# A change to a kernel

A Trainium2 kernel in raw Bass for eight cores. Each change is traced through the code before it is run; then its result is given, and at the end why.

## The inputs

From the reference program:

~~~python
kernel_name = 'mk_seq_preln_d2_jaxref_r8_130f69'
~~~

The reference program's inputs, by name, type and shape, before any split over the cores:

~~~text
L0_attn_x: float32 [2, 1024, 256]
L0_attn_wq: float32 [256, 256]
L0_attn_wk: float32 [256, 256]
L0_attn_wv: float32 [256, 256]
L0_attn_wo: float32 [256, 256]
L0_ffn_w1: float32 [682, 256]
L0_ffn_w3: float32 [682, 256]
L0_ffn_w2: float32 [256, 682]
L1_attn_Wq: float32 [256, 2048]
L1_attn_Wk: float32 [256, 512]
L1_attn_Wv: float32 [256, 512]
L1_attn_Wo: float32 [2048, 256]
L1_attn_bo: float32 [256]
L1_ffn_U: float32 [8, 256, 64]
L1_ffn_V: float32 [8, 64, 256]
L1_ffn_W1: float32 [256, 256]
L1_ffn_b1: float32 [256]
L1_ffn_W2: float32 [256, 8]
L1_ffn_b2: float32 [8]
~~~

## The kernel

This version passes the check below. Parts that the changes do not touch are left out, as marked.

~~~python
import concourse.bass as bass
from concourse import mybir
from contextlib import ExitStack
FP32 = mybir.dt.float32
FP32R = mybir.dt.float32r
BF16 = mybir.dt.bfloat16
ALU = mybir.AluOpType
ACT = mybir.ActivationFunctionType
AXIS = mybir.AxisListType
P = 128
BATCH, SEQ, DM = 2, 1024, 256
CORES = 8
SHARE = CORES // BATCH
TT = SEQ // P
NB = SEQ // P
OWN = SEQ // SHARE
OT = OWN // P
OB = P // SHARE
KC = DM // P
H0, HD0 = 16, 16
H1, G1, HD1 = 32, 8, 64
REP = H1 // G1
HID = int(2 * DM * 4 / 3)
HC = -(-HID // P)
EXPERTS, RANK = 8, 64
ER = EXPERTS * RANK // P
AUX = 6
# ... lines 28 to 30 left out
    def __init__(self, engine, semaphore, base=0):
        self.engine, self.semaphore, self.n, self.base = engine, semaphore, 0, base
# ... lines 33 to 36 left out
def row_norm(nc, ctx, name, tensors, x, tiles, xh, xl):
    rows = dict(zip(("stats", "mean_var", "var_eps", "std", "rstd"), tensors), xh=xh, xl=xl)
    for n in ("measured", "std_ready", "rstd_ready", "rows_ready", "turned", "high_ready", "low_ready"):
        rows[n] = ctx.enter_context(nc.semaphore(f"{name}_{n}"))
    per = min(4, tiles)
    return dict(rows, x=x, tiles=tiles, per=per, groups=tiles // per,
                slices=[slice(at, at + per) for at in range(0, tiles, per)])
def measure_rows(nc, dve, rows, t):
    group = t // rows["per"]
    tiles, mean_var = rows["slices"][group], rows["mean_var"]
    last = nc.vector.bn_stats(rows["stats"][:, t, :], rows["x"][:, t, :])
# ... lines 48 to 53 left out
        last = nc.vector.bn_aggr(mean_var[:, n, :], rows["stats"][:, n, :])
# ... lines 55 to 58 left out
def root_rows(nc, act, rows, group):
    tiles = rows["slices"][group]
    act.wait_ge(rows["measured"], 3 * group + 3)
    nc.scalar.activation(rows["std"][:, tiles], rows["var_eps"][:, tiles], ACT.Sqrt).then_inc(rows["std_ready"], 1)
def invert_rows(nc, dve, rows, group):
    tiles = rows["slices"][group]
    dve.wait_ge(rows["std_ready"], group + 1)
    nc.vector.reciprocal(rows["rstd"][:, tiles], rows["std"][:, tiles]).then_inc(rows["rstd_ready"], 1)
def normalise_rows(nc, dve, rows, group, xn):
    dve.wait_ge(rows["rstd_ready"], group + 1)
    for n, t in enumerate(range(rows["tiles"])[rows["slices"][group]]):
        last = nc.vector.tensor_scalar(xn[:, n, :], rows["x"][:, t, :], rows["mean_var"][:, t, 0:1],
                                       rows["rstd"][:, t:t + 1], ALU.subtract, ALU.mult)
    last.then_inc(rows["rows_ready"], 1)
def turn_rows(nc, pe, rows, group, xn, ident, banks):
    pe.wait_ge(rows["rows_ready"], group + 1)
# ... lines 75 to 77 left out
    last.then_inc(rows["turned"], 1)
def group_columns(rows, group):
    return slice(rows["per"] * P * group, rows["per"] * P * (group + 1))
def high_rows(nc, act, rows, group, banks):
    act.wait_ge(rows["turned"], group + 1)
    for c in range(KC):
        last = nc.scalar.activation(rows["xh"][:, c, group_columns(rows, group)], banks[:, c, 0:rows["per"] * P], ACT.Copy)
    last.then_inc(rows["high_ready"], 1)
def low_rows(nc, dve, rows, group, banks):
    cols = group_columns(rows, group)
    dve.wait_ge(rows["high_ready"], group + 1)
    for c in range(KC):
        last = nc.vector.tensor_tensor(rows["xl"][:, c, cols], banks[:, c, 0:rows["per"] * P], rows["xh"][:, c, cols],
                                       ALU.subtract)
    last.then_inc(rows["low_ready"], 1)
def split_weight(nc, pool, loaded, high_done, split, nth, raw, high, low):
    pool.wait_ge(loaded, 16)
    nc.gpsimd.tensor_copy(high, raw).then_inc(high_done, 1)
    pool.wait_ge(high_done, nth)
    nc.gpsimd.tensor_tensor(low, raw, high, ALU.subtract).then_inc(split, 1)
def three_pass(nc, out, pairs, low_wait=None):
    terms = [(a, bh) for (ah, al), (bh, bl) in pairs for a in (ah, al)]
    first_low = len(terms)
    terms += [(ah, bl) for (ah, al), (bh, bl) in pairs]
    for n, (a, b) in enumerate(terms):
        if n == first_low and low_wait:
            low_wait()
        last = nc.tensor.matmul(out, a, b, start=(n == 0), stop=(n == len(terms) - 1))
    return last
def layer0_attention(nc, rows, next_rows, x_dram, ident, masks_dram, psum, weight_parts, wq0, wk0, wv0, wo0, wo_sb, ternary, scales):
# ... lines 108 to 110 left out
    with ExitStack() as ctx:
        sb = lambda n, s, d=FP32: ctx.enter_context(nc.sbuf_tensor(f"a0_{n}", s, d))
        sem = lambda n: ctx.enter_context(nc.semaphore(f"a0_{n}"))
# ... lines 114 to 116 left out
        QUAD = 4
# ... lines 118 to 130 left out
        raw = [sb(f"raw{n}", [P, HC * DM]) for n in range(2)]
# ... lines 132 to 141 left out
        (ones_ready, summed, sign_steps, signs_done, edges_set) = map(sem, (
# ... lines 143 to 150 left out
        xh, xl = rows["xh"], rows["xl"]
# ... lines 152 to 159 left out
        (split_done, product, high_ready, low_done, values_copied, w_high, wo_in, masks_in, made, masks_made, cleared,
         zero_set, queries_zeroed, keys_zeroed) = map(sem, ("split", "product", "high_ready", "low_done", "values_copied", "w_high", "wo_in", "masks_in", "made",
                               "masks_made", "cleared", "zero_set", "queries_zeroed", "keys_zeroed"))
        def fetch(sp):
            for n, arrived in enumerate(x_in):
                tiles = slice(PIECE * n, PIECE * n + PIECE)
                sp.dma_start(rows["x"][:, tiles, :], x_dram[:, tiles, :]).then_inc(arrived, 16)
# ... lines 167 to 184 left out
        def prepare(pool):
# ... lines 186 to 199 left out
            for n, to in enumerate((mask_q, mask_k)):
                nc.gpsimd.tensor_copy(to[:, :], out_sb[:, n * P:n * P + P]).then_inc(masks_made, 1)
# ... lines 202 to 222 left out
        PROJ_BANKS, EARLY = 5, 10
        NORM_BANKS = [psum[:, 6:8, :], psum[:, 3:5, :]]
# ... lines 225 to 227 left out
        turned, copied, projected, added = map(sem, ("turned", "copied", "projected", "added"))
        (max_rows, values_ready, small_filled, small_free, scores_ready, exps_done, pvs_done, outs_copied,
         neg_ready, high_done, recip_done) = map(sem, (
# ... lines 231 to 239 left out
        SEGS = []
# ... lines 241 to 258 left out
        MAX_STEPS, TURN_STEP = 30, 32
        OUT_STEPS = (7, 12)
        ABS_STEPS, SCALE_STEPS = (1, 6, 24), (8, 14, 32)
        FIRST = [(n, "max", n, 0) for n in range(len(SEGS))] + [(len(SEGS), "turn", 0, 0)]
# ... lines 263 to 269 left out
        for quad in range(QUADS):
            steps = [[] for _ in STEPS]
            if quad + 1 < QUADS:
                own = [sum(many * (q1 - q0 + P) for _, _, many, q0, q1 in STEPS[:t + 1]) for t in range(MAX_STEPS)]
# ... lines 274 to 297 left out
        with nc.Block() as block:
            @block.sync
            def _(sp):
# ... lines 301 to 311 left out
                def put_max(quad):
                    sp.wait_ge(small_free, number["turn", 0, quad] + 1)
                    for row, part in ((MAX_ROW, max_high), (MAX_ROW + 1, max_low)):
                        sp.dma_start(q3[quad % 2][row:row + 1, :, :].rearrange("o h n -> o (h n)").bitcast(FP32),
                                     part[:, :].bitcast(FP32)).then_inc(max_rows, 16)
                def store(c, half):
                    cols = slice(512 * half, 512 * half + 512)
                    for w in range(2):
                        sp.wait_ge(low_done, PROJECTIONS.index((w, c, half)) + 1)
                        for part, tile in enumerate(dst[w]):
                            sp.dma_start(scratch[w][part, c, :, cols], tile[:, c, cols]).then_inc(stored[c][half], 16)
# ... lines 323 to 335 left out
                def load_ternary(n):
                    sp.dma_start(raw[n % 2][:, :], ternary[n][0].rearrange("p a b -> p (a b)")).then_inc(raw_in[n % 2], 16)
# ... lines 338 to 351 left out
            def _(pool):
# ... lines 353 to 368 left out
            def _(dve):
# ... lines 370 to 373 left out
                def take_signs(bank, n):
# ... lines 375 to 382 left out
                    signs = ternary[n][1]
# ... lines 384 to 386 left out
                    nc.vector.scalar_tensor_tensor(signs, raw[n % 2][:, :], half_scale[:, n:n + 1], signs.bitcast(FP32), ALU.is_gt,
                                                   ALU.subtract).then_inc(signs_done, 1)
                def small(n, kind, arg, quad):
                    bank = psum[:, small_bank(n), :]
# ... lines 391 to 408 left out
                    elif kind == "turn":
                        if quad > 0:
                            dve.wait_ge(max_rows, quad * 32)
                        nc.vector.tensor_copy(max_high[:, :], bank[0:QUAD * NB, 0:P]).then_inc(high_done, 1)
                        dve.wait_ge(high_done, quad + 1)
                        nc.vector.tensor_tensor(max_low[:, :], bank[0:QUAD * NB, 0:P], max_high[:, :],
                                                ALU.subtract).then_inc(small_free, 1)
                    else:
                        view = bank.rearrange("p (b h d) -> p b h d", b=4, h=QUAD)
                        nc.vector.reciprocal(recip[:, :, :], view[:, :, :, HD0]).then_inc(recip_done, 1)
                        dve.wait_ge(recip_done, 2 * quad + arg + 1)
                        slot, at = quad // PER_SLOT, QUAD * HD0 * (quad % PER_SLOT)
                        to = qh_flat[:, slot * SEQ + 512 * arg:slot * SEQ + 512 * arg + 512]
                        to = to.rearrange("p (b c) -> p b c", b=4)[:, :, at:at + QUAD * HD0]
# ... lines 423 to 426 left out
                def project(n):
# ... lines 428 to 432 left out
                    dve.wait_ge(high_ready, n + 1)
                    nc.vector.tensor_tensor(low[at].bitcast(FP32R), psum[:, n % PROJ_BANKS, :], high[at],
                                            ALU.subtract).then_inc(low_done, 1)
# ... lines 436 to 472 left out
            def _(act):
# ... lines 474 to 491 left out
                for n, (w, c, t) in enumerate(PROJECTIONS):
# ... lines 493 to 498 left out
                    else:
                        part = dst[w][0][:, c, 512 * t:512 * t + 512]
                        nc.scalar.activation(part.bitcast(FP32R), psum[:, n % PROJ_BANKS, :], ACT.Copy)\
                            .then_inc(high_ready, 1)
# ... lines 503 to 517 left out
                for t in range(TT):
                    if t == 1:
                        take_out_half(1)
                    act.wait_ge(turned, t + 1)
# ... lines 522 to 529 left out
            def _(pe):
                def small(n, kind, arg, quad):
                    bank = psum[:, small_bank(n), :]
                    if n >= RING:
                        pe.wait_ge(small_free, n + 1 - RING)
                    if kind == "max":
                        qb, h0, many, s, width = SEGS[arg]
                        if n == 0:
                            pe.wait_ge(masks_made, 2)
                            pe.wait_ge(rows["low_ready"], 2)
# ... lines 540 to 543 left out
                        for h in range(h0, h0 + many):
                            to = bank[:, (h - h0) * width:(h - h0) * width + width]
# ... lines 546 to 565 left out
                def scores(quad, t):
# ... lines 567 to 571 left out
                    for h in range(h0, h0 + many):
                        to = score_bank(n, many, q1 - q0)[:, h - h0, :]
# ... lines 574 to 591 left out
                def project(n):
# ... lines 593 to 595 left out
                    pe.wait_ge(rows["low_ready"], 1 + (t if w < 2 else t // 4))
# ... lines 597 to 603 left out
                    if n == 3:
                        pe.wait_ge(rows["low_ready"], 2)
                    bank = psum[:, n % PROJ_BANKS, :]
# ... lines 607 to 609 left out
                    else:
                        bank, cols = bank[:, 0:DM], slice(t * P, (t + 1) * P)
                        pairs = [((xh[:, k, cols], xl[:, k, cols]), (wh[w][:, k, :], wl[w][:, k, :])) for k in range(KC)]
                    three_pass(nc, bank, pairs).then_inc(product, 1)
# ... lines 614 to 639 left out
                def turn(t):
# ... lines 641 to 643 left out
                    for c in range(KC):
                        last = nc.tensor.transpose(psum[:, t % 2, c * P:c * P + P], qh[:, c, t * P:t * P + P],
                                                   ident[:, :])
                    last.then_inc(turned, 1)
                pe.wait_ge(wo_in, 16)
                turn(0)
                for t in range(TT):
# ... lines 651 to 655 left out
                    for c in range(KC):
                        last = nc.tensor.matmul(psum[:, 2 + t % 2, 0:DM], turned_sb[:, t % 2, c * P:c * P + P],
                                                wo_sb[:, c, :], start=(c == 0), stop=(c == KC - 1))
                    last.then_inc(projected, 1)
                    if t == 0:
                        small(*LAST_OUTS[1])
# ... lines 662 to 668 stand in the diff
        sem = lambda n: ctx.enter_context(nc.semaphore(f"f0_{n}"))
        xh, xl = rows["xh"], rows["xl"]
        scale_out = scales[:, 3:4]
        xn = sb("xn", [P, TT // 2, DM])
        gate = sb("gate", [P, 2, 512])
        zeros = sb("zeros", [P, P], FP32R)
        hidden_h, hidden_l = sb("hidden_h", [P, HC, 512], FP32R), sb("hidden_l", [P, HC, 512], FP32R)
        zeros_set = sem("zeros_set")
        (scale_ready, up_ready, gates_done, products_done, high_done, hidden_done, downs_done, out_ready,
         added) = map(sem, ("scale_ready", "up_ready", "gates_done", "products_done",
# ... lines 679 to 682 left out
        NORM_BANKS = psum[:, 6:8, :]
        NORM_ROOT, NORM_TURN = 2, 5
        SECOND_TURN = 1
        with nc.Block() as block:
            @block.sync
            def _(sp):
                fetch_more(sp)
                store_more(sp)
            @block.gpsimd
            def _(pool):
                prepare_more(pool)
            @block.vector
            def _(dve):
# ... lines 696 to 698 left out
                nc.vector.tensor_tensor(scale_out, scales[:, 1:2], scales[:, 2:3], ALU.mult).then_inc(scale_ready, 1)
# ... lines 700 to 710 left out
                for i in range(BLOCKS):
                    for c in range(HC):
# ... lines 713 to 724 left out
                        if i == 0 and c == SECOND_TURN:
                            low_rows(nc, dve, rows, 1, NORM_BANKS)
                        if i + 1 == BLOCKS and c == NORM_ROOT:
                            invert_rows(nc, dve, next_rows, 0)
                            normalise_rows(nc, dve, next_rows, 0, xn)
                        if i + 1 == BLOCKS and c == NORM_TURN:
                            low_rows(nc, dve, next_rows, 0, NORM_BANKS)
            @block.scalar
            def _(act):
                root_rows(nc, act, rows, 1)
                for i in range(BLOCKS):
                    for c in range(HC):
                        n = i * HC + c
                        act.wait_ge(up_ready, 2 * n + 1)
                        nc.scalar.activation(gate[:, c % 2, :], psum[:, UP[0] + c % 2, :], ACT.Silu,
                                             scale=scales[:, 0:1]).then_inc(gates_done, 1)
                        act.wait_ge(products_done, n + 1)
                        if i > 0:
                            if c + 1 < HC:
                                act.wait_ge(downs_done, (HC - 1) * (i - 1) + c + 1)
                            else:
                                act.wait_ge(out_ready, 4 * i)
# ... lines 747 to 757 stand in the diff
                    n = i * HC + c
                    if n >= 2:
                        if w == 0:
                            pe.wait_ge(gates_done, n - 1)
                        else:
                            pe.wait_ge(hidden_done, n - 1)
                    terms = [(k, part) for k in range(KC) for part in (xh, xl)]
                    for m, (k, part) in enumerate(terms):
                        last = nc.tensor.matmul(psum[:, UP[w] + c % 2, :], signs[w][:, k, c * P:c * P + P],
                                                part[:, k, i * 512:i * 512 + 512], start=(m == 0),
                                                stop=(m == len(terms) - 1))
                    last.then_inc(up_ready, 1)
                def down(i, c):
                    pe.wait_ge(hidden_done, i * HC + c + 1)
                    if c == 0:
# ... lines 773 to 775 left out
                        for t in range(0, 4, 2):
                            both = signs[2][:, 0:2, :].rearrange("p c n -> p (c n)")
                            nc.tensor.matmul(out_pair(t), zeros[:, :], both, start=True, stop=False)
                    for t in range(4):
                        for n, part in enumerate((hidden_h, hidden_l)):
                            last = nc.tensor.matmul(out_bank(t), part[:, c, t * P:t * P + P], signs[2][:, c, :], start=False,
# ... lines 782 to 786 left out
                for i in range(BLOCKS):
                    for c in range(HC):
                        n = i * HC + c
                        if n == SECOND_TURN + 1:
                            turn_rows(nc, pe, rows, 1, xn, ident, NORM_BANKS)
                        if i > 0 and c == 0:
                            pe.wait_ge(rows["low_ready"], 2)
                        up(i, c, 0)
                        if n >= 2:
                            down((n - 2) // HC, (n - 2) % HC)
                        up(i, c, 1)
                        if i + 1 == BLOCKS and c == NORM_TURN:
# ... lines 799 to 805 stand in the diff
    CHUNKS = [(0,), (1,), (2,), (3,), (4, 5), (6, 7)]
    NS = len(CHUNKS)
    STEPS = G1 * NS
    chunk_of = {kb: c for c, chunk in enumerate(CHUNKS) for kb in chunk}
    at_block = [REP * sum(width(b) for b in range(kb)) for kb in range(NB + 1)]
    blocks_upto = lambda c: CHUNKS[c][-1] + 1
    with ExitStack() as ctx:
# ... lines 813 to 818 stand in the diff
        values = sb("values", [P, NB, G1 * HD1])
        HOME = [slice(HD1 * a, HD1 * a + HD1) for a in range(2)]
        AWAY = HOME[::-1]
        probs = [arena[:, at_block[NB] * n:at_block[NB] * (n + 1)] for n in range(2)]
        straight, swapped = sb("straight", [P, 2, 512]), sb("swapped", [P, 2, 512])
        high = {kind: sb(f"{kind}_high", [P, 512], FP32R) for kind in "qk"}
        low = {kind: sb(f"{kind}_low", [P, 512], FP32R) for kind in "qk"}
        TURN = 32
        turned, recip = sb("turned", [P, 2 * OWN]), sb("recip", [P, 2 * OWN // TURN])
        table_loaded = sb("table_loaded", [P, 1])
        context = [sb(f"context{n}", [P, 2, OWN]) for n in range(2)]
        ones = sb("ones", [P, HD1])
        spare = lambda n: arena[:, at_block[NB] + TT * DM + 512 * n:at_block[NB] + TT * DM + 512 * (n + 1)]
        early_parts = {("k", 0, 1): (spare(0), spare(1)), ("q", 1): (spare(2), spare(3))}
        aux_in, key_aux_in, zeros_in = map(sem, ("aux_in", "key_aux_in", "zeros_in"))
        wo_in = [sem(f"wo_in{n}") for n in range(2)]
        def load_wo(sp, g):
            sp.dma_start(wo_sb[:, g % 2, :, :], wo1[g, :, :, :]).then_inc(wo_in[g % 2], 16)
        def load_aux(sp, g):
            at = AWAY[g % 2].start
            sp.dma_start(queries[g % 2][at:at + AUX, 1, :, :, :].bitcast(FP32).rearrange("r p a n -> r (p a n)"),
                         aux[AUX * g:AUX * g + AUX, :]).then_inc(aux_in, 16)
        taken, biased, completed = map(sem, ("taken", "biased", "completed"))
        expert_in = [sem(f"expert_in{n}") for n in range(len(expert_weights))]
        def fetch(sp):
            key_rows = aux[G1 * AUX:G1 * AUX + HD1, :]
            for n in range(2):
                for a in range(2):
                    sp.dma_start(keys_la[n][a][AWAY[a], :].bitcast(FP32), key_rows).then_inc(key_aux_in, 16)
                sp.dma_start(queries[n][AWAY[n].start + AUX:AWAY[n].stop, 1, :, :, :].bitcast(FP32)
                             .rearrange("r p a n -> r (p a n)"), key_rows[AUX:HD1, :]).then_inc(zeros_in, 16)
                load_aux(sp, n)
        (value_filled, values_done, item_filled, scores_ready, tanhs_done, exps_done, masks_done,
         mixes_done, adds_done, recip_done, context_done, wo_added, rotated, roped, summed, high_done, split_done,
         placed, setup) = map(sem, (
# ... lines 854 to 875 left out
        FIRST = [("k", 0, 0), ("q", 0), ("k", 0, 1), ("q", 1)]
# ... lines 877 to 899 left out
        def chunk(s):
            c = CHUNKS[s % NS]
            return probs[(s // NS) % 2][:, at_block[c[0]]:at_block[c[-1] + 1]]
        def table(it, t):
            if it[0] == "k":
                return t[:, 512 * it[2]:512 * it[2] + 512]
            own_cols = t[:, :].rearrange("p (b r) -> p b r", r=P)[:, :, 0:OB]
# ... lines 907 to 911 left out
        def place_keys(sp, pair, half):
# ... lines 913 to 918 left out
            move = lambda to, of: sp.dma_start(to.bitcast(FP32), of.bitcast(FP32)).then_inc(keys_in[half], 16)
# ... lines 920 to 929 left out
        def copy_keys(act):
# ... lines 931 to 933 left out
            for a in range(2):
                nc.scalar.activation(keys_hh[0][a][HOME[a], 0:512], hi[HOME[a], :], ACT.Copy).then_inc(placed, 1)
            act.wait_ge(split_done, r + 1)
            for a in range(2):
                nc.scalar.activation(keys_la[0][a][HOME[a], 0:512], lo[HOME[a], :], ACT.Copy).then_inc(placed, 1)
# ... lines 939 to 954 left out
        def copy_queries(act):
# ... lines 956 to 958 left out
            for part in range(2):
                nc.scalar.activation(queries[0][HOME[0], part, :, 0, :], hi[HOME[0], :, :], ACT.Copy).then_inc(placed, 1)
            act.wait_ge(split_done, r + 1)
            nc.scalar.activation(queries[0][HOME[1], 0, :, 1, :], lo[HOME[1], :, :], ACT.Copy).then_inc(placed, 1)
        with nc.Block() as block:
            @block.sync
            def _(sp):
# ... lines 966 to 968 left out
                for t in range(TT):
# ... lines 970 to 972 left out
                    sp.dma_start(own[own_rows, t // SHARE, :], x[0:OB, t, :]).then_inc(taken, 16)
# ... lines 974 to 977 left out
                for g in range(G1):
# ... lines 979 to 981 left out
                    if g == 3:
                        sp.wait_ge(taken, 16 * TT)
                        sp.wait_ge(rows["rows_ready"], 2)
                        for (raw, of, _), arrived in zip(expert_weights, expert_in):
                            sp.dma_start(raw, of).then_inc(arrived, 16)
# ... lines 987 to 992 left out
            def _(pool):
# ... lines 994 to 1000 left out
                for s in range(STEPS):
                    for kb in CHUNKS[s % NS]:
                        pool.wait_ge(exps_done, s + 1)
                        part = prob(s, kb).rearrange("k p a n -> k (p a) n")[:, :, 0:OB]
# ... lines 1005 to 1018 left out
            def _(act):
                def tanh(s):
# ... lines 1021 to 1028 left out
                    if len(CHUNKS[c]) == 1:
                        n = 2 * width(CHUNKS[c][0])
                        scores = psum[:, SLOT(s) // 512:SLOT(s) // 512 + 2, 0:n]
                        to = chunk(s).rearrange("k (b n) -> k b n", b=2)
                    else:
                        to = chunk(s)
                        scores = flat[:, SLOT(s):SLOT(s) + to.shape[1]]
                    nc.scalar.activation(to, scores, ACT.Tanh, scale=1.0 / (30.0 * HD1 ** 0.5)).then_inc(tanhs_done, 1)
                root_rows(nc, act, rows, 1)
# ... lines 1038 to 1043 stand in the diff
                        copy_keys(act)
                    if t == TT // 2 + 1:
                        copy_queries(act)
                    if t == TT - 1:
                        tanh(0)
                    act.wait_ge(value_filled, t + 1)
                    nc.scalar.activation(values[:, t, :], psum[:, VALUE_BANK(t), :], ACT.Copy).then_inc(values_done, 1)
                for s in range(ROUNDS):
                    if s + 1 < STEPS:
                        tanh(s + 1)
                    if s < STEPS:
                        act.wait_ge(tanhs_done, s + 1)
                        nc.scalar.activation(chunk(s), chunk(s), ACT.Exp, scale=30.0).then_inc(exps_done, 1)
                    if 0 <= s - SPLIT_FROM < len(splits):
                        n, k = splits[s - SPLIT_FROM]
                        raw, _, (hi, _) = expert_weights[n]
                        if k == 0:
                            act.wait_ge(expert_in[n], 16)
                        nc.scalar.activation(hi[:, k, :], raw[:, k, :], ACT.Copy).then_inc(expert_high, 1)
                root_rows(nc, act, next_rows, 0)
            @block.vector
            def _(dve):
                def rotate(it):
# ... lines 1067 to 1070 left out
                    bank = psum[:, item_bank(n), :]
# ... lines 1072 to 1075 left out
                def split(it):
                    r, kind = nth_rope[it], it[0]
                    mine = [i for i in ropes if i[0] == kind]
# ... lines 1079 to 1089 left out
                    elif kind == "k" and before >= 2:
                        _, pair, half = mine[before - 1] if before > 2 else mine[0]
# ... lines 1092 to 1097 left out
                    nc.vector.tensor_tensor(lo.bitcast(FP32R), straight[:, r % 2, :], hi.bitcast(FP32),
                                            ALU.subtract).then_inc(split_done, 1)
                def add_up(s):
                    g, c = divmod(s, NS)
                    for kb in CHUNKS[c]:
# ... lines 1103 to 1110 left out
                        to = prob(s, 0)[:, :, :, OB * kb:OWN]
                        to, of = (v.rearrange("k p a n -> k (p a) n") for v in (to, prob(s, kb)))
                        nc.vector.tensor_tensor(to, to, of, ALU.add).then_inc(adds_done, 1)
                def normalise(g, t=None):
# ... lines 1115 to 1118 left out
                    wide = cols.stop - cols.start
                    at = 2 * cols.start
                    mine, columns = turned[:, at:at + 2 * wide], recip[:, at // TURN:(at + 2 * wide) // TURN]
# ... lines 1122 to 1124 left out
                    nc.vector.transpose(mine, psum[:, item_bank(n), 0:2 * wide]).then_inc(recip_done, 1)
                    dve.wait_ge(recip_done, done + 1)
                    nc.vector.reciprocal(columns, mine.rearrange("p (b c) -> p b c", c=TURN)[:, :, 0]).then_inc(recip_done, 1)
# ... lines 1128 to 1137 left out
                def add_output(g, t=None):
# ... lines 1139 to 1146 left out
                    nc.vector.tensor_tensor(own[:, tiles, :], share, own[:, tiles, :], ALU.add).then_inc(wo_added, 1)
# ... lines 1148 to 1169 left out
                for t in range(OT):
                    nc.vector.tensor_tensor(own[:, t, :], own[:, t, :], bias[:, :], ALU.add).then_inc(biased, 1)
# ... lines 1172 to 1181 left out
                            normalise(*it[1:])
                        else:
                            add_output(*it[1:])
                for t in range(OT):
                    dve.wait_ge(wo_added, LAST + t + 1)
                    measure_rows(nc, dve, next_rows, t)
# ... lines 1188 to 1194 stand in the diff
                    if n >= 2 and it not in late_banks:
                        pe.wait_ge(*freed(n - 2))
# ... lines 1197 to 1206 stand in the diff
                        last = three_pass(nc, bank, [((wk_parts[0][:, k, m], wk_parts[1][:, k, m]),
                                                      (xh[:, k, cols], xl[:, k, cols])) for k in range(KC)])
                    elif kind == "den":
                        g = it[1]
                        if g == 0:
# ... lines 1212 to 1215 left out
                        wide = P if it in late_banks else OWN
                        to = bank[:, 0:2 * wide].rearrange("d (p n) -> d p n", p=2)
                        late_blocks = range(LATE_BLOCK, NB) if it in late_banks else []
                        blocks = [kb for kb in late_blocks if OB * kb < first + wide] + [0]
                        for kb in blocks:
                            if kb == 0:
                                pe.wait_ge(adds_done, ADDS * g + (ADDS if g < LAST else LATE_BLOCK - 1))
                            at = max(first, OB * kb)
                            for a in range(2):
                                of = prob(NS * g, kb)[:, :, a, at - OB * kb:first + wide - OB * kb]
                                last = nc.tensor.matmul(to[HOME[a], :, at - first:wide], ones[:, :], of,
# ... lines 1227 to 1243 left out
                def scores(s):
# ... lines 1245 to 1256 left out
                    for kb in CHUNKS[c]:
# ... lines 1258 to 1260 left out
                        if len(CHUNKS[c]) == 1:
                            parts = [(flat[:, at + 512 * p:at + 512 * p + 2 * n], q[:, :, p, :, :]) for p in range(2)]
                        else:
                            parts = [(flat[:, at:at + REP * n], q.rearrange("r w p a n -> r w (p a) n"))]
# ... lines 1265 to 1272 left out
                def mix(s):
# ... lines 1274 to 1279 left out
                    for kb in CHUNKS[c]:
                        for a in range(2):
                            out = psum[HD1 * a:HD1 * a + HD1, OUT(g), :].rearrange("d (p n) -> d p n", p=2)
                            last = nc.tensor.matmul(out[:, :, OB * kb:OWN], values[:, kb, HD1 * g:HD1 * g + HD1],
                                                    prob(s, kb)[:, :, a, :], start=(kb == 0), stop=(kb == NB - 1))
                    last.then_inc(mixes_done, 1)
                def value(t):
# ... lines 1287 to 1289 left out
                    three_pass(nc, psum[:, VALUE_BANK(t), :], [((xh[:, k, cols], xl[:, k, cols]), (wv_parts[0][:, k, :], wv_parts[1][:, k, :]))
                                                       for k in range(KC)]).then_inc(value_filled, 1)
                k0, q0, k1, q1 = FIRST
                item(k0)
                for t in range(TT // 2 - 1):
# ... lines 1295 to 1302 stand in the diff
                    value(t)
                pe.wait_ge(values_done, TT // 2)
                pe.wait_ge(key_aux_in, 64)
                pe.wait_ge(zeros_in, 32)
                scores(0)
# ... lines 1308 to 1317 left out
def expert_ffn(nc, rows, ident, psum, w1_parts, gate_sb, v_parts, u, select_sb, out):
    x = rows["x"]
    with ExitStack() as ctx:
        sb = lambda n, s, d=FP32: ctx.enter_context(nc.sbuf_tensor(f"f1_{n}", s, d))
        sem = lambda n: ctx.enter_context(nc.semaphore(f"f1_{n}"))
        xh, xl = rows["xh"], rows["xl"]
# ... lines 1324 to 1333 left out
        (v_seq, hidden_ready, hidden_done, vx_ready, vx_copied, logits_ready, shifted, exps_done,
         turned, alpha_split, shares_done, spread, mixed_done, out_ready, added, stored) = map(sem, (
# ... lines 1336 to 1340 left out
        NORM_BANKS = psum[:, 6:8, :]
        with nc.Block() as block:
            @block.sync
            def _(sp):
# ... lines 1345 to 1350 left out
            def _(dve):
# ... lines 1352 to 1365 left out
                nc.vector.tensor_tensor(logits[:, :, :], logits[:, :, :],
                                        top[:, :].unsqueeze(2).broadcast_to([P, OT, EXPERTS]),
                                        ALU.subtract).then_inc(shifted, 1)
                dve.wait_ge(turned, 1)
                dve.wait_ge(v_seq, SETUP)
                v.link(nc.vector.tensor_copy(alpha_h[0:EXPERTS, :], psum[0:EXPERTS, 7, 0:OWN]))
                nc.vector.tensor_tensor(alpha_l[0:EXPERTS, :], psum[0:EXPERTS, 7, 0:OWN], alpha_h[0:EXPERTS, :],
                                        ALU.subtract).then_inc(alpha_split, 1)
# ... lines 1374 to 1389 left out
            def _(act):
                high_rows(nc, act, rows, 0, NORM_BANKS)
                def copy_vx(c):
                    act.wait_ge(vx_ready, c + 1)
                    nc.scalar.activation(vx[:, c, :], psum[:, 2 + c, 0:OWN], ACT.Copy).then_inc(vx_copied, 1)
# ... lines 1395 to 1400 left out
            def _(pe):
# ... lines 1402 to 1404 left out
                pe.wait_ge(rows["high_ready"], 1)
# ... lines 1406 to 1409 left out
                pe.wait_ge(rows["low_ready"], 1)
# ... lines 1411 to 1448 left out
                last.then_inc(turned, 1)
# ... lines 1450 to 1459 left out
def constants(share):
    import numpy as np
    def parts(v):
        out, rest = [], np.asarray(v, np.float64)
        for _ in range(3):
# ... lines 1465 to 1477 left out
    aux = np.zeros((G1, AUX, REP, OWN), np.float32)
    for h in range(H1):
        for n, part in enumerate(parts(slopes[h] * own_position) + parts(slopes[h] * np.ones(OWN))):
# ... lines 1481 to 1495 left out
def build(nc, a, out):
    with ExitStack() as ctx:
        sb = lambda n, s, d=FP32: ctx.enter_context(nc.sbuf_tensor(n, s, d))
        psum = ctx.enter_context(nc.psum_tensor("psum", [P, 8, 512], FP32))
        own = sb("own", [P, OT, DM])
        ident = sb("ident", [P, P])
        x = sb("rows", [P, TT, DM])
        queries = [sb(f"queries{n}", [P, 2, 2, 2, OWN], FP32R) for n in range(2)]
        keys_la_all = sb("keys_la", [P, 2, 2, SEQ], FP32R)
        keys_la = [[keys_la_all[:, n, half, :] for half in range(2)] for n in range(2)]
        signs_flat = [queries[n][:, :, :, :, :].rearrange("r w p a n -> r (w p a n)")[:, 0:HC * DM] for n in range(2)]
        signs_flat.append(keys_la_all[:, :, :, :].rearrange("r n a s -> r (n a s)")[:, 0:HC * DM])
        scales = sb("scales", [P, 4])
        ternary = [(a[n], flat) for n, flat in zip(("w1", "w3", "w2"), signs_flat)]
        signs = [signs_flat[0].rearrange("p (k n) -> p k n", k=KC), signs_flat[1].rearrange("p (k n) -> p k n", k=KC),
# ... lines 1511 to 1513 left out
        xh, xl = sb("xh", [P, KC, SEQ], FP32R), sb("xl", [P, KC, SEQ], FP32R)
        norms = [row_norm(nc, ctx, f"norm{n}", stats, x, TT, xh, xl) for n in range(3)]
        norms.append(row_norm(nc, ctx, "norm3", stats, own, OT, xh[:, :, 0:OWN], xl[:, :, 0:OWN]))
        weight_parts = [queries[n][:, :, :, :, :].rearrange("r w p a n -> r (w p a n)") for n in range(2)]
        layer0_attention(nc, norms[0], norms[1], a["x"], ident, (a["mask_q"], a["mask_k"]), psum, weight_parts, a["wq0"], a["wk0"], a["wv0"],
                         a["wo0"], own[:, :, :], ternary, scales)
# ... lines 1520 to 1537 stand in the diff
            aux_dram = nc.dram_tensor("aux_scratch", [AUX_ROWS, SEQ], FP32).ap()
            gate_sb = (lsb("gate_b1", [P, KC])[:, :], lsb("gate_w2", [P, KC, EXPERTS])[:, :, :],
                       lsb("gate_b2", [P, EXPERTS])[:, :])
# ... lines 1541 to 1548 stand in the diff
                for raw, of, _, arrived in todo:
                    sp.dma_start(raw, of).then_inc(arrived, 16)
# ... lines 1551 to 1585 stand in the diff
                        for n in range(2)]
            v_parts = [t.rearrange("p (k n) -> p k n", k=KC) for t in keys_la[0]]
            select = keys_hh[0][1][:, 0:ER * P].rearrange("p (c n) -> p c n", c=ER)
            raw_at = lambda at, k, n: x_flat[:, at:at + k * n].rearrange("p (k n) -> p k n", k=k)
# ... lines 1590 to 1596 stand in the diff
    import numpy as np
    import concourse.bacc as bacc
    from concourse.bass_utils import run_bass_kernel_spmd
    def rows(w):
        w = np.ascontiguousarray(w)
        return np.ascontiguousarray(w.reshape(-1, P, w.shape[1]).transpose(1, 0, 2))
    i = {k: np.asarray(v) for k, v in inputs.items()}
    shared = {
# ... lines 1605 to 1609 left out
        "wq1": rows(i["L1_attn_Wq"]), "wk1": rows(i["L1_attn_Wk"]), "wv1": rows(i["L1_attn_Wv"]),
        "wo1": np.ascontiguousarray(i["L1_attn_Wo"].reshape(G1, 2, P, DM).transpose(0, 2, 1, 3)),
# ... lines 1612 to 1618 left out
    for core in range(CORES):
# ... lines 1620 to 1628 left out
    for core in range(CORES):
# ... lines 1630 to 1632 left out
~~~

## The check

Each version is built for the chip and then run in the instruction-level simulator with its race detector on. The run must end, and the outputs must be finite and agree with the reference within bounds. A version can fail by a data race, a semaphore race, a deadlock, NaN or inf, wrong values, a read of memory that it has not written, or a refusal by the build. The simulator fills memory that was never written with NaN and refuses most reads of bytes that still belong to an earlier tile. The race detector takes semaphore waits and drains, with what follows from them, as order. Queue order serves between TensorE's matmuls and transposes, except in the row-tile case below; on another engine it does not order a compute instruction's write after an earlier compute instruction's read, whatever the distance. It also counts as data races, when nothing orders them, two engines on one PSUM bank and 32-partition quadrant, reads included; two matmuls from different row tiles of one tiling mode into one bank and quadrant; and two Pool instructions in which different Q7 cores both read or both write the same 16 partitions, the cores being counted from each operand's start partition. A wait on an engine's compute instruction covers its earlier compute instructions. Most reads of SBUF or PSUM bytes last written under another tensor's name are refused, padding included.

## Change 1, to the kernel above

~~~diff
--- before.py
+++ after.py
@@ -662,7 +662,7 @@
                     if t == FIRST_NORM + 2:
                         turn_rows(nc, pe, next_rows, 0, next_xn, ident, NORM_BANKS[0])
                 keep_warm(WARM // 2)
-def ternary_ffn(nc, rows, next_rows, ident, psum, signs, scales, out_bank, out_pair, fetch_more, store_more, prepare_more, round_more):
+def ternary_ffn(nc, rows, next_rows, ident, psum, signs, scales, out_bank, out_pair, fetch_more, store_more, prepare_more, keep_own):
     x = rows["x"]
     with ExitStack() as ctx:
         sb = lambda n, s, d=FP32: ctx.enter_context(nc.sbuf_tensor(f"f0_{n}", s, d))
@@ -747,11 +747,11 @@
                         nc.scalar.activation(hidden_h[:, c, :], psum[:, UP[1] + c % 2, :], ACT.Copy).then_inc(high_done, 1)
                         if n == SECOND_TURN:
                             high_rows(nc, act, rows, 1, NORM_BANKS)
-                        round_more(act, n)
                         if i + 1 == BLOCKS and c == NORM_ROOT:
                             root_rows(nc, act, next_rows, 0)
                         if i + 1 == BLOCKS and c == NORM_TURN:
                             high_rows(nc, act, next_rows, 0, NORM_BANKS)
+                            keep_own(act, 0, NORM_BANKS)
             @block.tensor
             def _(pe):
                 def up(i, c, w):
@@ -799,7 +799,7 @@
                             turn_rows(nc, pe, next_rows, 0, xn, ident, NORM_BANKS)
                 down(BLOCKS - 1, HC - 2)
                 down(BLOCKS - 1, HC - 1)
-def layer1_attention(nc, rows, next_rows, own, ident, psum, arena, queries, keys_hh, keys_la, wv_parts, wk_parts, wq_parts, wo1, bias, aux, scales, out_bank,
+def layer1_attention(nc, rows, next_rows, own, ident, psum, arena, queries, keys_hh, keys_la, wv_parts, wk_parts, query_side, wo1, bias, aux, scales, out_bank,
                      keep, cos_sb, sin_sb, expert_weights):
     x = rows["x"]
     width = lambda kb: OWN - OB * kb
@@ -813,6 +813,7 @@
         sb = lambda n, s, d=FP32: ctx.enter_context(nc.sbuf_tensor(f"a1_{n}", s, d))
         sem = lambda n: ctx.enter_context(nc.semaphore(f"a1_{n}"))
         xh, xl = rows["xh"], rows["xl"]
+        wq_sb, own_t, own_kept, keep_own = query_side
         xn = arena[:, at_block[NB]:at_block[NB] + TT // 2 * DM].rearrange("p (t d) -> p t d", t=TT // 2)
         NORM_BANKS = psum[:, 4:6, :]
         wo_sb = sb("wo", [P, 2, 2, DM])
@@ -1038,6 +1039,7 @@
                 for t in range(TT):
                     if t == TT // 2 - 1:
                         high_rows(nc, act, rows, 1, NORM_BANKS)
+                        keep_own(act, 1, NORM_BANKS)
                         act.wait_ge(rows["std_ready"], 2)
                         nc.scalar.activation(table_loaded[:, :], rows["std"][:, 0:1], ACT.Tanh)
                     if t == TT // 2:
@@ -1188,7 +1190,6 @@
                 invert_rows(nc, dve, next_rows, 0)
             @block.tensor
             def _(pe):
-                own_cols = lambda part, k: part[:, k, :].rearrange("p (b r) -> p b r", r=P)[:, :, 0:OB]
                 def item(it):
                     n, kind = number[it], it[0]
                     bank = psum[:, item_bank(n), :]
@@ -1197,10 +1198,9 @@
                     if kind == "q":
                         for p in range(2):
                             m = slice((2 * it[1] + p) * P, (2 * it[1] + p) * P + P)
-                            low_wait = (lambda: pe.wait_ge(rows["low_ready"], 2)) if it == FIRST[1] and p == 0 else None
-                            last = three_pass(nc, bank[:, p * OWN:p * OWN + OWN],
-                                              [((wq_parts[0][:, k, m], wq_parts[1][:, k, m]),
-                                                (own_cols(xh, k), own_cols(xl, k))) for k in range(KC)], low_wait)
+                            for k in range(KC):
+                                last = nc.tensor.matmul(bank[:, p * OWN:p * OWN + OWN], wq_sb[:, k, m], own_t[:, k, :],
+                                                        start=(k == 0), stop=(k == KC - 1))
                     elif kind == "k":
                         m = slice(it[1] * P, it[1] * P + P)
                         cols = slice(512 * it[2], 512 * it[2] + 512)
@@ -1295,8 +1295,9 @@
                     value(t)
                 turn_rows(nc, pe, rows, 1, xn, ident, NORM_BANKS)
                 value(TT // 2 - 1)
-                pe.wait_ge(rows["high_ready"], 2)
+                pe.wait_ge(own_kept, 2 * KC)
                 item(q0)
+                pe.wait_ge(rows["low_ready"], 2)
                 item(k1)
                 item(q1)
                 for t in range(TT // 2, TT - 1):
@@ -1520,18 +1521,17 @@
         with ExitStack() as layer1:
             lsb = lambda n, s, d=FP32: layer1.enter_context(nc.sbuf_tensor(n, s, d))
             lsem = lambda n: layer1.enter_context(nc.semaphore(n))
-            wq_parts = [lsb(f"wq_{n}", [P, KC, H1 * HD1], FP32R) for n in "hl"]
+            wq_sb, own_t = lsb("wq", [P, KC, H1 * HD1]), lsb("own_t", [P, KC, OWN])
             wk_parts = [lsb(f"wk_{n}", [P, KC, G1 * HD1], FP32R) for n in "hl"]
             keys_hh = [[lsb(f"keys_hh{n}{half}", [P, SEQ], FP32R) for half in range(2)] for n in range(2)]
             arena = lsb("arena", [P, 2 * REP * sum(OWN - OB * kb for kb in range(NB))])
             def view(t, at, columns):
                 return t[:, KC * at:KC * (at + columns)].rearrange("p (k n) -> p k n", k=KC)
-            wide, broad = H1 * HD1, G1 * HD1
+            broad = G1 * HD1
             wv_parts = [view(t, 0, broad) for t in keys_hh[1]]
             todo = [(view(arena, 0, broad), a["wv1"], wv_parts, lsem("wv_loaded")),
-                    (view(arena, broad, broad), a["wk1"], [t[:, :, :] for t in wk_parts], lsem("wk_loaded")),
-                    (view(arena, 2 * broad, wide), a["wq1"], [t[:, :, :] for t in wq_parts], lsem("wq_loaded"))]
-            aux_at = KC * (2 * broad + wide)
+                    (view(arena, broad, broad), a["wk1"], [t[:, :, :] for t in wk_parts], lsem("wk_loaded"))]
+            aux_at = KC * 2 * broad
             AUX_ROWS = G1 * AUX + HD1
             aux_raw = arena[0:AUX_ROWS, aux_at:aux_at + SEQ]
             aux_r = keys_hh[0][0][0:AUX_ROWS, :]
@@ -1541,8 +1541,8 @@
             gate_dram = a["e_b1"], a["e_w2"], a["e_b2"].partition_broadcast(P)
             cos_sb, sin_sb = lsb("cos", [P, SEQ]), lsb("sin", [P, SEQ])
             keep, bias = lsb("keep_sb", [P, OB]), lsb("bias", [P, DM])
-            last_high, w_high, w_split, aux_loaded, aux_rounded, aux_stored, tables = map(lsem, (
-                "last_high", "w_high", "w_split", "aux_loaded", "aux_rounded", "aux_stored", "tables"))
+            w_high, w_split, aux_loaded, aux_rounded, aux_stored, tables, own_kept = map(lsem, (
+                "w_high", "w_split", "aux_loaded", "aux_rounded", "aux_stored", "tables", "own_kept"))
             def fetch_more(sp):
                 sp.dma_start(aux_raw[0:G1 * AUX, :], a["aux"]).then_inc(aux_loaded, 16)
                 sp.dma_start(aux_raw[G1 * AUX:AUX_ROWS, :], a["key_aux"]).then_inc(aux_loaded, 16)
@@ -1551,35 +1551,28 @@
                 for to, of in ((cos_sb, a["cosines"]), (sin_sb, a["sines"]), (keep, a["keep"]),
                                (bias, a["bo1"].partition_broadcast(P))):
                     sp.dma_start(to[:, :], of).then_inc(tables, 16)
+                sp.dma_start(wq_sb[:, :, :], a["wq1"]).then_inc(tables, 16)
                 for to, of in zip(gate_sb, gate_dram):
                     sp.dma_start(to, of).then_inc(tables, 16)
             def store_more(sp):
                 sp.wait_ge(aux_rounded, 1)
                 sp.dma_start(aux_dram, aux_r.bitcast(FP32)).then_inc(aux_stored, 16)
                 sp.wait_ge(aux_stored, 16)
-                sp.wait_ge(tables, 112)
-            last_raw, _, last_parts, last_in = todo[-1]
-            PIECES, FIRST_PIECE = 4, 4
-            piece = lambda t, n: t[:, :, wide // PIECES * n:wide // PIECES * (n + 1)]
-            def round_more(act, chunk):
-                n = chunk - FIRST_PIECE
-                if n == 0:
-                    act.wait_ge(last_in, 16)
-                if 0 <= n < PIECES:
-                    nc.scalar.activation(piece(last_parts[0], n), piece(last_raw, n), ACT.Copy).then_inc(last_high, 1)
+                sp.wait_ge(tables, 128)
             def prepare_more(pool):
                 pool.wait_ge(aux_loaded, 32)
                 nc.gpsimd.tensor_copy(aux_r, aux_raw).then_inc(aux_rounded, 1)
-                for n, (raw, _, parts, arrived) in enumerate(todo[:-1]):
+                for n, (raw, _, parts, arrived) in enumerate(todo):
                     split_weight(nc, pool, arrived, w_high, w_split, n + 1, raw, *parts)
-                pool.wait_ge(last_in, 16)
-                for n in range(PIECES):
-                    pool.wait_ge(last_high, n + 1)
-                    nc.gpsimd.tensor_tensor(piece(last_parts[1], n), piece(last_raw, n), piece(last_parts[0], n), ALU.subtract)\
-                        .then_inc(w_split, 1)
             out_pair = lambda t: psum[:, 4 + t // 2, 0:2 * DM]
             out_bank = lambda t: out_pair(t)[:, DM * (t % 2):DM * (t % 2) + DM]
-            ternary_ffn(nc, norms[1], norms[2], ident, psum, signs, scales, out_bank, out_pair, fetch_more, store_more, prepare_more, round_more)
+            def keep_own(act, group, banks):
+                half = OWN // 2
+                for k in range(KC):
+                    mine = banks[:, k, :].rearrange("p (b r) -> p b r", r=P)[:, :, 0:OB]
+                    to = own_t[:, k, half * group:half * group + half].rearrange("p (b r) -> p b r", r=OB)
+                    nc.scalar.activation(to, mine, ACT.Copy).then_inc(own_kept, 1)
+            ternary_ffn(nc, norms[1], norms[2], ident, psum, signs, scales, out_bank, out_pair, fetch_more, store_more, prepare_more, keep_own)
             x_flat = x[:, :, :].rearrange("p t d -> p (t d)")
             ranks = ER * P
             w1_parts = [keys_hh[0][0][:, n * KC * DM:(n + 1) * KC * DM].rearrange("p (k n) -> p k n", k=KC)
@@ -1590,7 +1583,7 @@
             expert_weights = [(raw_at(0, KC, DM), a["e_w1"], w1_parts),
                               (raw_at(KC * DM, KC, ranks), a["e_vt"], v_parts),
                               (raw_at(KC * (DM + ranks), ER, P), a["select"], (select, None))]
-            layer1_attention(nc, norms[2], norms[3], own, ident, psum, arena, queries, keys_hh, keys_la, wv_parts, wk_parts, wq_parts,
+            layer1_attention(nc, norms[2], norms[3], own, ident, psum, arena, queries, keys_hh, keys_la, wv_parts, wk_parts, (wq_sb, own_t, own_kept, keep_own),
                              a["wo1"], bias, aux_dram, scales, out_bank, keep, cos_sb, sin_sb, expert_weights)
             expert_ffn(nc, norms[3], ident, psum, w1_parts, gate_sb, v_parts, a["e_u"], select, out)
 def kernel(**inputs):
~~~

### Trace

1. Hunks in order.
 - `ternary_ffn` signature: `round_more` becomes `keep_own`.
 - ScalarE loop in `ternary_ffn`: `round_more(act, n)` goes; after `high_rows(nc, act, next_rows, 0, NORM_BANKS)` comes `keep_own(act, 0, NORM_BANKS)`, on `psum[:, 6:8, :]`.
 - `layer1_attention` signature: `wq_parts` becomes `query_side`, unpacked to `wq_sb, own_t, own_kept, keep_own`.
 - ScalarE in layer 1, t == 3: `keep_own(act, 1, NORM_BANKS)` on `psum[:, 4:6, :]`.
 - TensorE: `own_cols` goes; "q" items become plain FP32 matmuls of `wq_sb` and `own_t`.
 - TensorE order: wait `own_kept` 2*KC before `item(q0)`, wait `low_ready` 2 after it.
 - Build: buffers `wq` and `own_t`, `todo` loses wq, `aux_at` shifts, `last_high` goes, `own_kept` arrives, `tables` target 112 to 128, the split of wq is removed, `keep_own` defined.

2. Shapes of `keep_own`. OWN = 1024/4 = 256, half = 128, OB = 32. `banks[:, k, :]` is 512 columns; with r = 128 it is 4 blocks, `0:OB` leaves [128, 4, 32]. The target `own_t[:, k, 128*group : 128*group+128]` with r = 32 is [128, 4, 32]. For group 0, k = 0 and 1 fill columns 0..127; group 1 fills 128..255. All of `own_t` is written before use, in FP32, by ScalarE from PSUM to SBUF, a legal path. Shapes agree.

3. Do the matmuls fit? `wq_sb[:, k, m]` is [128, 128], `own_t[:, k, :]` is [128, 256], and the output is 256 columns at p*256 inside one bank. Both operands are FP32 tensors in SBUF. For p = 0 the flags are start at k = 0, stop at k = 1; then p = 1 starts at k = 0. That start clears the written-bits of the bank, but the p = 0 group is already complete, so nothing accumulates there afterwards. The values stand.

4. Loading of `wq_sb`. `fetch_more` issues `sp.dma_start(wq_sb[:, :, :], a["wq1"]).then_inc(tables, 16)`. The counts on `tables`: four tables, one wq, three gate tensors, 8*16 = 128. `store_more` ends in `sp.wait_ge(tables, 128)`, inside the block that closes before layer 1. The count agrees, and the wait asks for the full total, so no partial completion can satisfy it.

5. Waits belonging to the removed blocks. `last_high` was incremented by `round_more` and waited on in `prepare_more`; both sides are gone. `last_in` was used in those same two places. `w_split` loses PIECES increments, and no printed line waits for it at a number including them. `split_weight` still uses `n + 1` on `w_high` over the two remaining entries. No wait is orphaned in the printed lines.

6. Space. The old pair `wq_parts` held 2 * KC * 512... more exactly H1 * HD1 = 2048, so 2 * 2 * 2048 * 4 = 32 KiB per partition. The new ones hold 2 * 2048 * 4 = 16 KiB plus 2 * 256 * 4 = 2 KiB. The total falls. `aux_at` becomes 2 * 2 * 512 = 2048 columns, after the two raw views, which end at 2 * 1024 = 2048. No overlap.

7. Can layer 1 deadlock? TensorE runs `turn_rows(..., rows, 1, ...)`, then `value(3)`, then waits `own_kept` for 4. ScalarE at t = 3 waits `turned` 2, copies the high part, and does two copies in `keep_own`. Group 0 gave 2 in the preceding function, so 4 is reached without anything from `item(q0)`. The `low_ready` wait then needs VectorE's `low_rows` for group 1, which needs only `high_ready` 2 from ScalarE. The loop does not close on itself.

8. Who else uses banks 6 and 7 while `keep_own(act, 0, NORM_BANKS)` reads them? ScalarE first executes `high_rows`: it waits `turned`, copies c = 0 and c = 1, and the last copy carries `.then_inc(rows["high_ready"], 1)`. Then it issues the two new activations, reading bank 6 (k = 0) and bank 7 (k = 1), all 128 partitions. On VectorE, at the same chunk `i + 1 == BLOCKS and c == NORM_TURN`, stands `low_rows(nc, dve, next_rows, 0, NORM_BANKS)`. Its body waits `dve.wait_ge(rows["high_ready"], group + 1)`, that is 1, and then reads `banks[:, c, 0:rows["per"] * P]` for c = 0 and 1: the whole of bank 6, then of bank 7, all partitions.

9. Is anything ordering those? The value 1 of `high_ready` comes with the last copy of `high_rows`, before either activation of `keep_own`. The new activations increment `own_kept`, whose only printed wait is `pe.wait_ge(own_kept, 2 * KC)` in layer 1. VectorE has no wait on it, and `low_rows` is unchanged. In the opposite direction, `keep_own` holds no wait, so ScalarE does not wait on `low_ready` either. Could the VectorE lines left out before `low_rows` bring an order? What they may wait for at this chunk from ScalarE is `gates_done` or `high_done` of chunk 5, both issued ahead of `high_rows`; the next increments from ScalarE after `keep_own` belong to chunk 6, which come after this point in ScalarE's stream and need that chunk's products from VectorE (`act.wait_ge(products_done, n + 1)`). A wait on the gate of chunk 6 at chunk 5 is not seen, and is not needed for the product. The two streams are therefore released together by `high_ready`.

10. What does that overlap mean? The Trainium skill's page on PSUM states that two engines on one bank × quadrant collide, ScalarE read against VectorE read included, at any columns, and that colliding reads return wrong data. The check counts this as a data race, reads included. So the ScalarE read of bank 6 against the VectorE read of bank 6 is unordered, and likewise for bank 7.

11. The same pattern in layer 1. `keep_own(act, 1, NORM_BANKS)` follows `high_rows(nc, act, rows, 1, NORM_BANKS)` on banks 4 and 5. The VectorE call for group 1 is in lines left out, but `low_ready` 2 is waited for by TensorE, and `low_rows` as printed waits only `high_ready` 2. The second occurrence is likely, though its line is not shown.

12. Later writers of the banks. After the group 0 copies, TensorE in `ternary_ffn` writes `out_bank` in banks 4 and 5, not 6 and 7. In layer 1 the `own_kept` wait covers the ScalarE reads before `item(q0)` writes. These places close.

13. Weighing. Shapes, counts, loads, space and semaphore cycles hold. The unordered PSUM access of ScalarE's new copies against VectorE's `low_rows`, in banks 6 and 7, does not depend on timing, since order is judged by waits. It is met already in `ternary_ffn`, before layer 1. The forecast is a data race reported as a PSUM bank conflict.

Verdict before the run: it fails with a data race (chance of passing: 5 in 100).

### Result

The version failed with a data race.

~~~text
PsumBankConflict: PSUM bank conflict (core 0): DVE READ(psum) and the earlier Activation READ(psum) both use PSUM bank 6, partitions 0-31, and nothing orders them: the earlier instruction is Activation instruction #223 and engine DVE is only synchronized with Activation instructions through #222.
Prior Instruction I-2949 : ACT Activation out=[dt.float32@own_t_set:[[512, 128], [1, 128]]] in=[dt.float32@psum_set+3072:[[4096, 128], [128, 4], [1, 32]], 0, 1, 0] func=ActivationFunctionType.Copy  update:S[own_kept]++1
Current Instruction I-2881 : DVE TensorTensor wait:S[norm2_high_ready]>=1 out=[dt.float32r@xl_set:[[2048, 128], [1, 512]]] in=[dt.float32@psum_set+3072:[[4096, 128], [1, 512]], dt.float32r@xh_set:[[2048, 128], [1, 512]]] op=AluOpType.subtract 
~~~

## Trying a fix

Steps 8 and 9 found it: I-2949, Activation #223, increments `own_kept`, while I-2881 waits only for `norm2_high_ready` 1, covering Activation through #222. Placing both `keep_own` calls before `high_rows`, behind `turned`, makes `high_ready` cover them, including step 11's likely repeat.

~~~diff
--- before.py
+++ after.py
@@ -751,6 +751,6 @@
                             root_rows(nc, act, next_rows, 0)
                         if i + 1 == BLOCKS and c == NORM_TURN:
+                            keep_own(act, 0, NORM_BANKS)
                             high_rows(nc, act, next_rows, 0, NORM_BANKS)
-                            keep_own(act, 0, NORM_BANKS)
             @block.tensor
             def _(pe):
@@ -1039,6 +1039,6 @@
                 for t in range(TT):
                     if t == TT // 2 - 1:
+                        keep_own(act, 1, NORM_BANKS)
                         high_rows(nc, act, rows, 1, NORM_BANKS)
-                        keep_own(act, 1, NORM_BANKS)
                         act.wait_ge(rows["std_ready"], 2)
                         nc.scalar.activation(table_loaded[:, :], rows["std"][:, 0:1], ACT.Tanh)
@@ -1568,4 +1568,5 @@
             out_bank = lambda t: out_pair(t)[:, DM * (t % 2):DM * (t % 2) + DM]
             def keep_own(act, group, banks):
+                act.wait_ge(norms[2]["turned"], group + 1)
                 half = OWN // 2
                 for k in range(KC):
~~~

The `high_ready` increment now follows both `keep_own` reads in ScalarE's stream, so the wait of `low_rows` covers them in both groups. The added wait is the one `high_rows` makes next on the same `norms[2]` semaphore, so it adds no cycle, and no count or buffer changes. The remaining risk is a hidden fault in the FP32 query path or in a left-out user of the removed names; it looks small. Chance of passing: 88 in 100.

The patched version passed the check.

The pass confirms that both `keep_own` calls can stand ahead of `high_rows` without a new race, deadlock or wrong value; the patched version was not run on a chip. It cures the fault and keeps the whole change. It gives up the overlap of the `keep_own` copies with `low_rows`, which was the fault itself. The layer 1 move was not tested alone, so its need is not proven.

## Why change 1 failed

The deciding rule, in the check and on the Trainium skill's PSUM page, is that two engines on one bank and quadrant conflict where nothing orders them, reads included. Before the change, `high_ready` separated `high_rows` from `low_rows`, and ScalarE read nothing further from those banks there. A chip could be harmed too: that page measured overlapping ScalarE and VectorE reads raising `PSUM_COLLISION` and mostly returning wrong data. The failing version was not run on a chip.

The trace in hindsight. The forecast of a data race was right, and steps 8 to 10 decided it.

Step 9 is false in "the next increments from ScalarE after `keep_own` belong to chunk 6". HID = 682 gives HC = 6, so chunks run 0 to 5, NORM_TURN = 5 is the last chunk of the last block, and no chunk 6 follows. Its conclusion stands.

Step 9 also touched left-out VectorE lines; the message settles that they give no order. Step 11 rested on an unseen `low_rows` call; the failing run stopped earlier, so that second conflict stays only likely. Step 12 relied on unprinted item banks.

To carry over. When a change adds a read of a PSUM bank on one engine, look for what orders it against every other engine's access to that bank and quadrant, reads included. A read issued after the increment that releases the other engine is not covered by the wait on that increment, and needs an order of its own.
